# A change to a kernel

A Trainium2 kernel in raw Bass. Each change is traced through the code before it is run; then its result is given, and at the end why.

## The inputs

From the reference program:

~~~python
kernel_name = 'mk_seq_postln_d4_jaxref_r8_20bae8'
~~~

The reference program's inputs, by name, type and shape:

~~~text
L0_attn_x: float32 [4, 512, 128]
L0_attn_Wq: float32 [1024, 128]
L0_attn_Wk: float32 [1024, 128]
L0_attn_Wv: float32 [1024, 128]
L0_attn_Wa: float32 [1024, 128]
L0_attn_ba: float32 [1024]
L0_attn_Wb: float32 [16, 128]
L0_attn_bb: float32 [16]
L0_attn_Wg: float32 [1024, 128]
L0_attn_Wo: float32 [128, 1024]
L0_attn_qcw: float32 [1024, 1, 4]
L0_attn_qcb: float32 [1024]
L0_attn_kcw: float32 [1024, 1, 4]
L0_attn_kcb: float32 [1024]
L0_attn_vcw: float32 [1024, 1, 4]
L0_attn_vcb: float32 [1024]
L0_attn_ln_w: float32 [64]
L0_attn_ln_b: float32 [64]
L0_ffn_w1_w: float32 [512, 128]
L0_ffn_w1_s: float32 [512]
L0_ffn_w2_w: float32 [512, 128]
L0_ffn_w2_s: float32 [512]
L0_ffn_h1_w: float32 [512, 512]
L0_ffn_h1_s: float32 [512]
L0_ffn_h2_w: float32 [512, 512]
L0_ffn_h2_s: float32 [512]
L0_ffn_w3_w: float32 [128, 512]
L0_ffn_w3_s: float32 [128]
L1_attn_Wq: float32 [128, 128]
L1_attn_bq: float32 [128]
L1_attn_Wk: float32 [128, 128]
L1_attn_bk: float32 [128]
L1_attn_Wv: float32 [128, 128]
L1_attn_bv: float32 [128]
L1_attn_Wo: float32 [128, 128]
L1_attn_bo: float32 [128]
L1_attn_Wpk: float32 [128, 128]
L1_attn_bpk: float32 [128]
L1_attn_Wpq: float32 [128, 128]
L1_attn_bpq: float32 [128]
L1_attn_rel_emb: float32 [128, 128]
L1_ffn_t_emb: float32 [4, 128]
L1_ffn_sw1: float32 [128, 256]
L1_ffn_sb1: float32 [256]
L1_ffn_sw3: float32 [128, 256]
L1_ffn_sb3: float32 [256]
L1_ffn_sw2: float32 [256, 128]
L1_ffn_sb2: float32 [128]
L1_ffn_w1: float32 [8, 128, 128]
L1_ffn_b1: float32 [8, 128]
L1_ffn_w2: float32 [8, 128, 128]
L1_ffn_b2: float32 [8, 128]
L2_attn_time_maa_x: float32 [1, 1, 128]
L2_attn_time_maa_w: float32 [1, 1, 128]
L2_attn_time_maa_k: float32 [1, 1, 128]
L2_attn_time_maa_v: float32 [1, 1, 128]
L2_attn_time_maa_r: float32 [1, 1, 128]
L2_attn_time_maa_w1: float32 [128, 128]
L2_attn_time_maa_w2: float32 [4, 32, 128]
L2_attn_time_decay: float32 [1, 1, 128]
L2_attn_time_decay_w1: float32 [128, 64]
L2_attn_time_decay_w2: float32 [64, 128]
L2_attn_time_faaaa: float32 [8, 16]
L2_attn_W_r: float32 [128, 128]
L2_attn_W_k: float32 [128, 128]
L2_attn_W_v: float32 [128, 128]
L2_attn_W_o: float32 [128, 128]
L2_attn_ln_g: float32 [128]
L2_attn_ln_b: float32 [128]
L2_ffn_W: float32 [128, 128]
L2_ffn_b: float32 [128]
L2_ffn_V_r: float32 [128, 32]
L2_ffn_C: float32 [128, 32]
L3_attn_wq: float32 [128, 128]
L3_attn_wk: float32 [128, 128]
L3_attn_wv: float32 [128, 128]
L3_ffn_Ws1: float32 [128, 512]
L3_ffn_bs1: float32 [512]
L3_ffn_Ws2: float32 [256, 128]
L3_ffn_bs2: float32 [128]
L3_ffn_We1: float32 [12, 128, 768]
L3_ffn_be1: float32 [12, 768]
L3_ffn_We2: float32 [12, 384, 128]
L3_ffn_be2: float32 [12, 128]
L3_ffn_Wr: float32 [128, 12]
L3_ffn_br: float32 [12]
~~~

## The kernel

This version passes the check below. Parts that the changes do not touch are left out, as marked.

~~~python
import itertools
from contextlib import ExitStack
import numpy as np
import concourse.bass as bass
from concourse import mybir
F32 = mybir.dt.float32
BF16 = mybir.dt.bfloat16
ALU = mybir.AluOpType
ACT = mybir.ActivationFunctionType
AXX = mybir.AxisListType.X
P = 128
B, T = 4, 512
# ... lines 13 to 52 left out
def layernorm(c, loads):
# ... lines 54 to 60 left out
    with ExitStack() as ctx:
# ... lines 62 to 91 left out
        def _(eng):
            for b in range(B):
                eng.wait_ge(mean, base + b + 1)
                eng.tensor_tensor(D[:, b, :], c.R[:, b, :], c.ps[:, b, :], ALU.subtract).then_inc(centred, 1)
# ... lines 96 to 135 left out
def ternary_ffn(c):
# ... lines 137 to 157 left out
    SPAN, ROW = 64, 256
    c.bands = [[c.nc.dram_tensor(f"da_bands{i}{j}", (UNITS * P * ROW,), F32, kind="Internal").ap() for j in range(2)] for i in range(2)]
    with ExitStack() as ctx:
# ... lines 161 to 184 left out
        def _(eng):
# ... lines 186 to 199 left out
            def last(b):
                eng.wait_ge(act_done, acts["gelu", b, 1, HT - 1])
                for k in range(HT):
                    mm = eng.matmul(c.ps[:, 4, :], w3[:, k, :], H3[:, k, :], start=k == 0, stop=k == HT - 1)
                mm.then_inc(tiles, 1)
            eng.wait_ge(loaded, 16 * len(pairs))
            for b in range(B):
                for m in ORDER:
                    if m == 3 and b:
                        last(b - 1)
# ... lines 210 to 214 left out
            last(B - 1)
# ... lines 216 to 371 left out
def routed_ffn(c):
# ... lines 373 to 386 left out
    with ExitStack() as ctx:
# ... lines 388 to 454 left out
        def _(eng):
            eng.wait_ge(s["scattered"], 16 * 2 * NT)
            for i, (first, last) in enumerate(FETCH):
                if i:
                    eng.wait_ge(s["fetched"], 16 * i)
                eng.dma_start(XS[:, first:last, :], slots[first * P:last * P, :].rearrange("(j p) x -> p j x", p=P)).then_inc(s["fetched"], 16)
# ... lines 461 to 612 left out
        def _(eng):
# ... lines 614 to 635 left out
            eng.tensor_tensor(part[:, 0, :], top[:, 1, :], top[:, 0, :], ALU.subtract).then_inc(s["gap"], 1)
# ... lines 637 to 646 left out
            step(eng.tensor_tensor(begins[:, :], ends[:, :], count[:, :], ALU.subtract))
            step(eng.tensor_tensor(upto[:, :, :], upto[:, :, :], each[:, :, :], ALU.subtract))
# ... lines 649 to 723 left out
def rwkv_attention(c):
# ... lines 725 to 732 left out
    with ExitStack() as ctx:
# ... lines 734 to 949 left out
        def _(eng):
            def x(b):
                return c.X[:, b, PAD:PAD + T]
            def shift(b):
                eng.tensor_tensor(xx[:, :], c.X[:, b, PAD - 1:PAD + T - 1], x(b), ALU.subtract).then_inc(chain, 1)
# ... lines 955 to 985 left out
            def centre(b):
                eng.wait_ge(ym, b + 1)
                eng.wait_ge(yo, 2 * b + 1)
                eng.tensor_tensor(centred[:, :], Y[:, :], TAIL, ALU.subtract).then_inc(yc, 1)
# ... lines 990 to 1059 left out
UNITS = QT * QUAD
def rotary_attention(c):
    d = c.dram
    NITER = B * GROUPS
    SIDES, PARTS, ROWS = 2, 3, 64
# ... lines 1065 to 1070 left out
    names = ("loaded", "projected", "multiplied", "pooled", "cast", "split", "written", "packed0", "packed1", "packed2", "scores",
             "maxima", "turned", "kept", "parted", "shifts", "tscores", "exps", "mixed", "tokens", "values",
# ... lines 1073 to 1079 left out
    with ExitStack() as ctx:
# ... lines 1081 to 1084 left out
        F = c.sb("ra_F", [P, SIDES, T], ctx)
        split = bf16("ra_split", [P, SIDES, PARTS, T], ctx)
# ... lines 1087 to 1132 left out
        def _(eng):
            def write_queries(b):
                eng.wait_ge(s["split"], b * SIDES + 1)
                for part, first, times in REPEATED:
                    eng.dma_start(parts[b % 2][0, first:first + times].rearrange("i p t -> p i t"),
                                  split[:, 0, part, :].unsqueeze(1).to_broadcast([P, times, T])).then_inc(s["written"], 16)
            def write_keys(b):
                eng.wait_ge(s["split"], b * SIDES + 2)
                for first, count in CYCLED:
                    eng.dma_start(parts[b % 2][1, first:first + count].rearrange("i p t -> p i t"),
                                  split[:, 1, 0:count, :]).then_inc(s["written"], 16)
# ... lines 1144 to 1179 left out
        def _(eng):
            def project(b, i):
                if b >= 2:
                    eng.wait_ge(s["multiplied"], b * NPROJ + i)
                eng.matmul(ps[:, project_bank(b, i), :], W[:, i, :], c.X[:, b, PAD:PAD + T], start=True, stop=True).then_inc(s["projected"], 1)
# ... lines 1185 to 1223 left out
            def transposed(V):
# ... lines 1225 to 1228 left out
                if V >= 3:
                    eng.wait_ge(s["exps"], V - 2)
                eng.matmul(ps[:, tscore_bank(V), :], KS[0:DEPTH, g, h, k * P:(k + 1) * P], QS[0:DEPTH, g, h, :],
                           start=True, stop=True).then_inc(s["tscores"], 1)
            def mix(m, k):
# ... lines 1234 to 1238 left out
                eng.wait_ge(s["exps"], UNITS * m + QUAD * k + QUAD)
# ... lines 1240 to 1295 left out
        def _(eng):
            def high(b, j):
                eng.wait_ge(s["pooled"], 2 * (b * SIDES + j) + 1)
                if b:
                    eng.wait_ge(s["written"], 16 * WRITES * b)
                eng.activation(split[:, j, 0, :], F[:, j, :], ACT.Copy).then_inc(s["cast"], 1)
            def middle(b, j):
                eng.wait_ge(s["pooled"], 2 * (b * SIDES + j) + 2)
                eng.activation(split[:, j, 1, :], F[:, j, :], ACT.Copy).then_inc(s["cast"], 1)
# ... lines 1305 to 1320 left out
            def exponential(m, v):
# ... lines 1322 to 1325 left out
                eng.activation(PT[:, k % 2, h, :], ps[:, tscore_bank(UNITS * m + v), :], ACT.Exp).then_inc(s["exps"], 1)
# ... lines 1327 to 1355 left out
        def _(eng):
            def total(b, j):
                eng.wait_ge(s["multiplied"], b * NPROJ + 2 * j + 2)
                eng.wait_ge(s["split"], (b - 1) * SIDES + SIDES)
                eng.tensor_tensor(F[:, j, :], tmp[:, 2 * j, :], tmp[:, 2 * j + 1, :], ALU.add).then_inc(s["pooled"], 1)
            def rest(b, j):
                eng.wait_ge(s["cast"], 2 * (b * SIDES + j) + 1)
                eng.tensor_tensor(F[:, j, :], F[:, j, :], split[:, j, 0, :], ALU.subtract).then_inc(s["pooled"], 1)
            def last(b, j):
                eng.wait_ge(s["cast"], 2 * (b * SIDES + j) + 2)
                eng.tensor_tensor(split[:, j, 2, :], F[:, j, :], split[:, j, 1, :], ALU.subtract).then_inc(s["split"], 1)
            def part(m):
                eng.wait_ge(s["kept"], m + 1)
                eng.tensor_tensor(shift[:, :], shift[:, :], shifts[:, 0, :], ALU.subtract).then_inc(s["parting"], 1)
# ... lines 1370 to 1372 left out
                eng.tensor_tensor(shifts[:, 2, :], shift[:, :], shifts[:, 1, :], ALU.subtract).then_inc(s["parted"], 1)
            for j in range(SIDES):
                total(1, j)
                rest(1, j)
                last(1, j)
            part(0)
            for m in range(NITER):
# ... lines 1380 to 1388 left out
                if g == 3 and b + 2 < B:
                    last(b + 2, 0)
                    total(b + 2, 1)
                if g == 0 and b and b + 1 < B:
                    last(b + 1, 1)
        @block.vector
        def _(eng):
            def multiply(b, i):
                if b >= 1:
                    eng.wait_ge(s["pooled"], 2 * ((b - 1) * SIDES + i // 2) + 1)
                eng.wait_ge(s["projected"], b * NPROJ + i + 1)
                eng.tensor_tensor(tmp[:, i, :], rope[:, i, :], ps[:, project_bank(b, i), :], ALU.mult).then_inc(s["multiplied"], 1)
            def first_total(j):
                eng.wait_ge(s["multiplied"], 2 * j + 2)
                eng.tensor_tensor(F[:, j, :], tmp[:, 2 * j, :], tmp[:, 2 * j + 1, :], ALU.add).then_inc(s["pooled"], 1)
            def first_rest(j):
                eng.wait_ge(s["cast"], 2 * j + 1)
                eng.tensor_tensor(F[:, j, :], F[:, j, :], split[:, j, 0, :], ALU.subtract).then_inc(s["pooled"], 1)
            def first_last(j):
                eng.wait_ge(s["cast"], 2 * j + 2)
                eng.tensor_tensor(split[:, j, 2, :], F[:, j, :], split[:, j, 1, :], ALU.subtract).then_inc(s["split"], 1)
            def maximum(m, u):
                if u == 0 and m >= 2:
                    eng.wait_ge(s["turned"], m - 1)
                eng.wait_ge(s["scores"], UNITS * m + u + 1)
                eng.tensor_reduce(top[:, m % 2, u:u + 1], ps[:, score_bank(UNITS * m + u), :], AXX, ALU.max, negate=True).then_inc(s["maxima"], 1)
            def invert(b, bank, i, pieces):
                cols = slice(i * T // pieces, (i + 1) * T // pieces)
                eng.wait_ge(s["placed"], 2 * b + 1)
                eng.reciprocal(ratio[:, cols], ps[:, bank, cols]).then_inc(s["divided"], 1)
            def divide(b, bank, pieces):
                eng.wait_ge(s["placed"], 2 * b + 2)
                eng.wait_ge(s["divided"], divided(b) + pieces)
                eng.tensor_tensor(ratio[:, :], ps[:, bank, :], ratio[:, :], ALU.mult).then_inc(s["divided"], 1)
            def finish(b, pieces):
                eng.wait_ge(s["divided"], divided(b) + pieces + 1)
                eng.tensor_tensor(c.R[:, b, :], c.X[:, b, PAD:PAD + T], ratio[:, :], ALU.add)
            eng.wait_ge(s["roped"], 32)
            multiply(0, 0)
            multiply(0, 1)
            first_total(0)
            multiply(0, 2)
            first_rest(0)
            multiply(0, 3)
            first_last(0)
            first_total(1)
            multiply(1, 0)
            first_rest(1)
            multiply(1, 1)
            first_last(1)
            multiply(1, 2)
            multiply(1, 3)
            for m in range(LEAD):
                for u in range(UNITS):
                    maximum(m, u)
            for m in range(NITER):
                b, g = m // GROUPS, m % GROUPS
                for v in range(UNITS):
                    if m + LEAD < NITER:
                        maximum(m + LEAD, v)
                    if g == 0 and b and v in (8, 10, 12, 14):
                        invert(b - 1, SIDE_BANK, (v - 8) // 2, PIECES)
                    if g == 1 and b and v == 8:
                        divide(b - 1, SIDE_BANK, PIECES)
                    if g == 1 and b and v == 10:
                        finish(b - 1, PIECES)
                    if g >= 2 and b + 2 < B and v in (8, 12):
                        multiply(b + 2, 2 * (g - 2) + (v == 12))
            invert(B - 1, 0, 0, 1)
            divide(B - 1, 1, 1)
            finish(B - 1, 1)
def relative_attention(c):
    d, nc = c.dram, c.nc
    SPAN, BAND = 64, 192
    ROW = SPAN + BAND
    WIDE = 3 * SPAN + P
    NITER = B * GROUPS
    TOTAL = NITER * UNITS
    LAST = NITER * QT
    AHEAD, BEHIND, STAGES, RING = 5, 2, 3, 6
    LEAD = AHEAD * QUAD
    PARTS, BLOCKS, ROWS, FIXED, UPPER = 3, 8, 64, 96, 67
    QUERIES, KEYS = range(2)
    SIDES = 2
    CHOSEN, SELECTED, JUMPED = 6, 11, 13
    TABLED = JUMPED + 4 + 4
    CLEARED, BLANKED = 8, 2
    QUERIES_SPLIT, KEYS_SPLIT = 4, 3
    CASTS, POOLED, SIDED, PROJECTED = 5, 7, 3, 4
# ... lines 1478 to 1484 stand in the diff
    PK, PQ = 2, 3
    parts = [nc.dram_tensor(f"da_parts{i}", (SIDES, GROUPS, BLOCKS * QUAD * DH, T), BF16, kind="Internal").ap() for i in range(2)]
    steps = [nc.dram_tensor(f"da_steps{i}", (2 * HEADS, PARTS, T), BF16, kind="Internal").ap() for i in range(2)]
    table_parts = nc.dram_tensor("da_table_parts", (2, BLOCKS, P, BAND), BF16, kind="Internal").ap()
    fixed_parts = nc.dram_tensor("da_fixed_parts", (HEADS, PARTS, BAND), BF16, kind="Internal").ap()
    def skewed(buf, t, half):
        first = (t * QUAD * P + half * 64) * ROW + SPAN
        return bass.AP(buf.tensor, buf.offset + first, [[ROW - 1, 64], [P * ROW, QUAD], [1, BAND]])
    def bf16(name, shape, ctx):
        return ctx.enter_context(nc.sbuf_tensor(name, shape, BF16))
    with ExitStack() as ctx:
        W = c.sb("da_W", [P, 3, P], ctx)
        place = c.sb("da_place", [P, GROUPS, P], ctx)
        bias = c.sb("da_bias", [P, 4], ctx)
        bv = c.sb("da_bv", [P, P], ctx)
        bo = c.sb("da_bo", [P, 1], ctx)
        heads = c.sb("da_heads", [P, HEADS], ctx)
        PT = c.sb("da_PT", [P, 2, QUAD, T], ctx)
        early = PT[:, :, :, :].rearrange("p s h t -> p (s h t)")
        rel = early[:, 0:256].rearrange("p (k x) -> p k x", k=2)
        Wp = early[:, 256:512].rearrange("p (k x) -> p k x", k=2)
        pairs = [(Wp, d["da_Wp"]), (rel, d["da_rel"]), (bias[:, :], d["da_bias"]), (W[:, :, :], d["da_W"]), (heads[:, :], d["da_heads"]),
                 (bv[:, :], d["da_bv"]), (bo[:, :], d["da_bo"]), (place[:, :, :], d["da_place"])]
        AT = bf16("da_AT", [P, HEADS, BAND], ctx)
        Q = bf16("da_Q", [P, 2, GROUPS, QUAD, T], ctx)
        K = bf16("da_K", [P, GROUPS, QUAD, T], ctx)
        QL, QU = Q[:, 0, :, :, :], Q[:, 1, :, :, :]
        packed_ones = 1.0019378662109375
        def operand(tile, first, last):
            return tile[first:last, :, :, :].rearrange("p g h t -> p (g h t)")
        def clear(eng, rows, value):
            eng.memset(rows.bitcast(F32), value).then_inc(s["cleared"], 1)
        def half_ones(eng, half):
            clear(eng, QL[FIXED:P, half * GROUPS // 2:(half + 1) * GROUPS // 2, :, :].rearrange("p g h t -> p (g h t)"), packed_ones)
        def relative_pool_blanks(eng):
            clear(eng, operand(K, ROWS, FIXED), packed_ones)
            clear(eng, operand(K, FIXED, P), 0.0)
            half_ones(eng, 0)
            eng.wait_ge(s["cleared"], 3)
            clear(eng, AT[ROWS:, :, :].rearrange("p h x -> p (h x)"), 0.0)
            eng.wait_ge(s["cleared"], 4)
            half_ones(eng, 1)
        ends = c.sb("da_ends", [P, 1], ctx)
        chosen = c.sb("da_chosen", [P, HEADS], ctx)
        raised = c.sb("da_raised", [P, 2, 2, HEADS], ctx)
        jump = c.sb("da_jump", [2 * HEADS, 1], ctx)
        ps = c.ps
        pkq = early[:, 512:768].rearrange("p (k x) -> p k x", k=2)
        tables = early[:, 768:1152].rearrange("p (k x) -> p k x", k=2)
        fixed = early[0:HEADS, 2048:2240]
        A_table, B_table = tables[:, 0, :], tables[:, 1, :]
        count = [0]
        def relative_tensor_tables(eng):
            eng.wait_ge(s["loaded"], 16 * len(pairs))
            eng.matmul(ps[:, 1, 0:P], Wp[:, 0, :], rel[:, 0, :], start=True, stop=True)
            eng.matmul(ps[:, 1, P:2 * P], Wp[:, 1, :], rel[:, 1, :], start=True, stop=True).then_inc(s["projected"], 1)
            for _ in range(4):
                eng.matmul(ps[:, 3, :], c.ones_mean[:, :], c.R[:, 0, :], start=True, stop=True)
            eng.wait_ge(s["tables"], CHOSEN)
            eng.matmul(ps[0:HEADS, 2, 0:BAND], chosen[:, :], tables[:, 0, :], start=True, stop=True).then_inc(s["projected"], 1)
            for _ in range(4):
                eng.matmul(ps[:, 3, :], c.ones_mean[:, :], c.R[:, 0, :], start=True, stop=True)
        def relative_vector_tables(eng, b):
            def table(ins):
                count[0] += 1
                ins.then_inc(s["tables"], 1)
            def settled():
                eng.wait_ge(s["tables"], count[0])
            pk, pq = pkq[:, 0, :], pkq[:, 1, :]
            pk_low, pk_up, pq_low, pq_up = pk[:, 0:1], pk[:, P - 1:P], pq[:, P - 1:P], pq[:, 0:1]
            if b == 0:
                table(eng.memset(raised[:, :, :, :], 0.0))
                table(eng.memset(jump[:, :], 0.0))
                eng.wait_ge(s["loaded"], 16 * len(pairs))
                eng.wait_ge(s["projected"], 1)
                table(eng.tensor_tensor(pkq[:, :, :], ps[:, 1, 0:2 * P].rearrange("p (k x) -> p k x", k=2),
                                        bias[:, PK:PQ + 1].unsqueeze(2).to_broadcast([P, 2, P]), ALU.add))
                settled()
            elif b == 1:
                table(eng.tensor_scalar(chosen[:, :], heads[:, :], pq_low, -scale, ALU.mult, ALU.mult))
                table(eng.tensor_scalar(A_table[:, 0:P], pk, pk_low, None, ALU.subtract))
                table(eng.tensor_scalar(A_table[:, P:], pk_up.to_broadcast([P, BAND - P]), pk_low, None, ALU.subtract))
                assert count[0] == CHOSEN, count
                table(eng.tensor_tensor(ends[:, 0:1], bias[:, Wq:Wq + 1], pq_low, ALU.add))
            elif b == 2:
                table(eng.tensor_scalar(B_table[:, 0:SPAN + 1], pq_up.to_broadcast([P, SPAN + 1]), pq_low, scale, ALU.subtract, ALU.mult))
                table(eng.tensor_scalar(B_table[:, SPAN + 1:], pq[:, 0:P - 1], pq_low, scale, ALU.subtract, ALU.mult))
# ... lines 1572 to 1575 left out
        F = c.sb("da_F", [P, SIDES, T], ctx)
        split = bf16("da_split", [P, SIDES, PARTS, T], ctx)
# ... lines 1578 to 1586 left out
        wide = c.sb("da_wide", [P, UNITS, 32], ctx)
# ... lines 1588 to 1608 left out
        def projections(b, i):
            return TABLE_PRODUCTS + PROJECTED * b + i
# ... lines 1611 to 1629 left out
        def wide_tile(t):
            return wide[:, t * QUAD:(t + 1) * QUAD, :].rearrange("p h c -> p (h c)")
        def copied(eng, U):
            eng.wait_ge(s["probs_s" if U % 2 else "probs_v"], U // 2 + 1)
        @block.sync
        def _(eng):
# ... lines 1636 to 1638 left out
            def write_queries(m):
                b, g = m // GROUPS, m % GROUPS
                eng.wait_ge(s["pooled"], POOLED * b + QUERIES_SPLIT)
                buf, at = group(m, QUERIES)
                rows = slice(g * QUAD * DH, (g + 1) * QUAD * DH)
                for part, first, times in REPEATED:
                    dst = bass.AP(buf, at + first * BLOCK, [[T, QUAD * DH], [BLOCK, times], [1, T]])
                    eng.dma_start(dst, split[rows, QUERIES, part, :].unsqueeze(1).to_broadcast([QUAD * DH, times, T])).then_inc(s["written"], 16)
                if g == 0:
                    eng.wait_ge(s["pooled"], POOLED * (b + 1))
                    eng.dma_start(steps[b % 2], step_split[:, :, :]).then_inc(s["written"], 16)
            def write_keys(m):
                b, g = m // GROUPS, m % GROUPS
                eng.wait_ge(s["pooled"], POOLED * b + KEYS_SPLIT)
                buf, at = group(m, KEYS)
                rows = slice(g * QUAD * DH, (g + 1) * QUAD * DH)
                for first, count in CYCLED:
                    dst = bass.AP(buf, at + first * BLOCK, [[T, QUAD * DH], [BLOCK, count], [1, T]])
                    eng.dma_start(dst, split[rows, KEYS, 0:count, :]).then_inc(s["written"], 16)
            def pack(m):
# ... lines 1659 to 1663 left out
                for tile, side in ((K, KEYS), (QL, QUERIES)):
# ... lines 1665 to 1681 left out
            def write_bands(j):
                M, t = j // QT, j % QT
                eng.wait_ge(s["ab_copied"], (j + 1) * QUAD)
# ... lines 1685 to 1705 left out
            eng.wait_ge(s["emptied"], 1)
# ... lines 1707 to 1735 left out
        def _(eng):
            def prepared(b, i, w):
                bank = ps[:, prepared_bank(b, i), :]
                eng.matmul(bank, W[:, w, :], c.X[:, b, PAD:PAD + T], start=True, stop=True).then_inc(s["projected"], 1)
            def steps_up(b):
# ... lines 1741 to 1744 left out
                for side in (QUERIES, KEYS):
                    mm = eng.matmul(bank, raised[:, side, :, :].rearrange("p k h -> p (k h)"), F[:, side, :],
                                    start=side == QUERIES, stop=side == KEYS)
                mm.then_inc(s["projected"], 1)
            def tokens(b):
# ... lines 1750 to 1752 left out
                mm.then_inc(s["projected"], 1)
            def band(v):
# ... lines 1755 to 1759 left out
                if v >= 2:
                    eng.wait_ge(s["ab_copied"], v - 1 if v < LEAD else v)
# ... lines 1762 to 1764 left out
            def score(U):
# ... lines 1766 to 1768 left out
                first, edge, last = t * P, (t + 1) * P, (t + 1) * P + SPAN
                at, at_lo, at_hi = slice(first, edge), slice(first, first + 64), slice(first + 64, edge)
                if u == 0:
                    eng.wait_ge(s["wide"], doubled(m))
# ... lines 1773 to 1775 left out
                if U >= 3:
                    eng.wait_ge(s["exps"], U - 2)
                eng.matmul(bank[:, 0:edge], QL[:, g, h, at], K[:, g, h, 0:edge], start=True, stop=False)
                if t < QT - 1:
                    eng.matmul(bank[:, last:], QU[:, g, h, at], K[:, g, h, last:], start=False, stop=False)
                    eng.matmul(lo[:, edge:last], QU[:, g, h, at_lo], K[:, g, h, edge:last], start=False, stop=False)
                    eng.matmul(hi[:, edge:last], QL[:, g, h, at_hi], K[:, g, h, edge:last], start=False, stop=False)
# ... lines 1783 to 1786 left out
            def turn(U):
                eng.wait_ge(s["exps"], U + 1)
# ... lines 1789 to 1793 left out
            def mix(S, blocks):
                m, t = S // QT, S % QT
                b, g = m // GROUPS, m % GROUPS
                if blocks[0] == 0:
                    if t == 0:
                        eng.wait_ge(s["sided"], SIDED * (b + 1))
                        if m:
                            eng.wait_ge(s["normed"], m)
# ... lines 1802 to 1810 left out
            def invert(m):
                eng.wait_ge(s["wide"], widened(m))
                if m:
                    eng.wait_ge(s["added_up"], m + 1)
# ... lines 1815 to 1819 left out
            def put(m):
                eng.wait_ge(s["normed"], m + 1)
# ... lines 1822 to 1828 left out
            eng.wait_ge(s["emptied"], 1)
            for v in range(LEAD):
                band(v)
            eng.wait_ge(s["blanked"], BLANKED)
            score(0)
            score(1)
            for m in range(NITER + 1):
                b, g = m // GROUPS, m % GROUPS
                for u in range(UNITS):
# ... lines 1838 to 1853 left out
                    if g == 0 and b + 1 < B and m < NITER:
                        if u == 11:
                            if m:
                                eng.wait_ge(s["added_up"], m + 1)
# ... lines 1858 to 1863 left out
                    if g == 1 and b + 1 < B and u == 0:
                        eng.wait_ge(s["cast"], CASTS * (b + 1) + 3)
                        tokens(b + 1)
        @block.scalar
        def _(eng):
            def pack_tables():
# ... lines 1870 to 1879 left out
                eng.wait_ge(s["emptied"], 1)
# ... lines 1881 to 1884 left out
            def high(b, j):
# ... lines 1886 to 1888 left out
                eng.activation(split[:, j, 0, :], F[:, j, :], ACT.Copy).then_inc(s["cast"], 1)
            def keep_steps(b):
                eng.wait_ge(s["projected"], projections(b, 3))
                src = ps[0:2 * HEADS, prepared_bank(b, 2), :]
                if b == 0:
                    eng.wait_ge(s["tables"], JUMPED)
                eng.activation(step, src, ACT.Identity, bias=jump[:, 0:1])
                eng.activation(step_split[:, 0, :], src, ACT.Identity, bias=jump[:, 0:1]).then_inc(s["cast"], 1)
            def middle(b, j, after):
                eng.wait_ge(s["pooled"], POOLED * b + after)
                eng.activation(split[:, j, 1, :], F[:, j, :], ACT.Copy).then_inc(s["cast"], 1)
            def band(v):
                j, h = v // QUAD, v % QUAD
                if h == 0 and j >= STAGES:
                    eng.wait_ge(s[f"wrote{j % STAGES}"], 32 * (j // STAGES))
                eng.wait_ge(s["ab"], v + 1)
                eng.activation(AB[:, j % STAGES, h, :, :], ps[:, band_bank(v), 0:2 * BAND].rearrange("p (k x) -> p k x", k=2), ACT.Copy)\
                   .then_inc(s["ab_copied"], 1)
            def exponential(U):
                m, u = U // UNITS, U % UNITS
                eng.wait_ge(s["maxima"], 2 * U + 2)
                if U >= 2:
                    eng.wait_ge(s["probs_t"], U - 1)
                if u == 0 and m >= 2:
                    eng.wait_ge(s["inverted"], m - 1)
                eng.activation(E[:, U % 2, :], ps[:, score_bank(U), :], ACT.Exp, bias=top[:, u:u + 1],
                               accum_out=total[:, m % 2, u:u + 1]).then_inc(s["exps"], 1)
            def copy(U):
                S, h = U // QUAD, U % QUAD
                eng.wait_ge(s["probs_t"], U + 1)
                if S >= 2:
                    eng.wait_ge(s["mixed"], S - 1)
                eng.activation(PT[:, S % 2, h, :], ps[:, 2 + U % 2, :], ACT.Copy).then_inc(s["probs_s"], 1)
            def keep(m):
                eng.wait_ge(s["wide_t"], m + 1)
                if m:
                    eng.wait_ge(s["normed"], m)
                eng.activation(IT[:, :], ps[:, SIDE_BANK, :], ACT.Copy).then_inc(s["wide_c"], 1)
            for j in range(SIDES):
                high(0, j)
            keep_steps(0)
            middle(0, KEYS, 1)
            middle(0, QUERIES, 2)
            pack_tables()
            blank = c.X[:, 0, PAD + T:PAD + T + SPAN].unsqueeze(1).to_broadcast([P, RING * QUAD, SPAN])
            units = across[:, 0:RING * QUAD * WIDE].rearrange("p (u x) -> p u x", x=WIDE)
            eng.activation(units[:, :, 0:SPAN], blank, ACT.Copy)
            eng.activation(across[:, RING * QUAD * WIDE:], c.X[:, 0, PAD + T:PAD + T + SPAN], ACT.Copy)
            for half in range(2):
                corner = units[64 - 64 * half:128 - 64 * half, :, SPAN + (P + SPAN) * half:2 * SPAN + (P + SPAN) * half]
                eng.activation(corner, blank[64 - 64 * half:128 - 64 * half, :, :], ACT.Copy)\
                   .then_inc(s["blanked"], 1)
            for v in range(LEAD):
                band(v)
            for m in range(NITER + 1):
                b, g = m // GROUPS, m % GROUPS
                for u in range(UNITS):
                    U = m * UNITS + u
                    if m < NITER:
                        exponential(U)
                        if U + LEAD < TOTAL:
                            band(U + LEAD)
                    if U and U % 2 == 0 and U <= TOTAL:
                        copy(U - 1)
                    if m and u == 3:
                        keep(m - 1)
                    if g == 0 and b + 1 < B and m < NITER:
                        if u in (13, 14):
                            high(b + 1, u - 13)
                        if u == 15:
                            keep_steps(b + 1)
                    if g == 1 and b + 1 < B and u < 2:
                        middle(b + 1, KEYS if u == 0 else QUERIES, u + 1)
        @block.gpsimd
        def _(eng):
            def less(b, j, cast):
                eng.wait_ge(s["cast"], CASTS * b + cast)
                eng.tensor_tensor(F[:, j, :], F[:, j, :], split[:, j, 0, :], ALU.subtract).then_inc(s["pooled"], 1)
            def last(b, j, cast):
                eng.wait_ge(s["cast"], CASTS * b + cast)
                eng.tensor_tensor(split[:, j, 2, :], F[:, j, :], split[:, j, 1, :], ALU.subtract).then_inc(s["pooled"], 1)
# ... lines 1970 to 1979 stand in the diff
                eng.tensor_copy(step_split[:, 1, :], step).then_inc(s["pooled"], 1)
                eng.wait_ge(s["pooled"], POOLED * b + 6)
                eng.tensor_tensor(step_split[:, 2, :], step, step_split[:, 1, :], ALU.subtract).then_inc(s["pooled"], 1)
            def double(m):
                g = m % GROUPS
                eng.wait_ge(s[f"packed{m % 2}"], 16 * PACKS * (m // 2 + 1))
                eng.tensor_copy(QU[0:ROWS, g, :, :].rearrange("p h t -> p (h t)").bitcast(F32),
                                QL[0:ROWS, g, :, :].rearrange("p h t -> p (h t)").bitcast(F32)).then_inc(s["wide"], 1)
            prepare(0)
            complete(0)
            for m in range(3):
                double(m)
            for m in range(NITER):
                b, g = m // GROUPS, m % GROUPS
                if g == 0 and b + 1 < B:
                    prepare(b + 1)
                    complete(b + 1)
                if m + 3 < NITER:
                    double(m + 3)
                eng.wait_ge(s["inverted"], m + 1)
                if m:
                    eng.wait_ge(s["wide_t"], m)
                eng.tensor_copy(wide[:, :, :], inverse[:, :].unsqueeze(2).to_broadcast([P, UNITS, 32])).then_inc(s["wide"], 1)
        @block.vector
        def _(eng):
            def table(ins):
                count[0] += 1
                ins.then_inc(s["tables"], 1)
            def settled():
                eng.wait_ge(s["tables"], count[0])
            def queries(b):
                eng.wait_ge(s["projected"], projections(b, 1))
                if b:
                    eng.wait_ge(s["pooled"], POOLED * b)
                eng.tensor_scalar(F[:, QUERIES, :], ps[:, prepared_bank(b, 0), :], ends[:, 0:1], scale, ALU.add, ALU.mult).then_inc(s["sided"], 1)
            def keys(b):
                eng.wait_ge(s["projected"], projections(b, 2))
                eng.tensor_scalar(F[:, KEYS, :], ps[:, prepared_bank(b, 1), :], bias[:, Wk:Wk + 1], None, ALU.add).then_inc(s["sided"], 1)
            def values(b):
                eng.wait_ge(s["projected"], projections(b, 4))
                if b >= 2:
                    eng.wait_ge(s["mixed"], QT * GROUPS * (b - 1))
                eng.tensor_tensor(V[:, b % 2, :, 0:P], ps[:, prepared_bank(b, 3), :].rearrange("p (k x) -> p k x", k=QT),
                                  bv[:, :].unsqueeze(1).to_broadcast([P, QT, P]), ALU.add).then_inc(s["sided"], 1)
            def three(fp32, split):
                table(eng.tensor_copy(split(0), fp32))
                settled()
                table(eng.tensor_tensor(fp32, fp32, split(0), ALU.subtract))
                settled()
                table(eng.tensor_copy(split(1), fp32))
                settled()
                table(eng.tensor_tensor(split(2), fp32, split(1), ALU.subtract))
            def maximum(U):
                m, u, b, g, t, h = where(U)
                bank = ps[:, score_bank(U), :]
                first, last = max(t * P - SPAN, 0), min(t * P + P + SPAN, T)
                skip = first - (t * P - SPAN)
                eng.wait_ge(s["scores"], U + 1)
                eng.tensor_tensor(bank[:, first:last], bank[:, first:last], window[:, slot(U), skip:skip + last - first],
                                  ALU.add).then_inc(s["maxima"], 1)
                eng.wait_ge(s["maxima"], 2 * U + 1)
                eng.tensor_reduce(top[:, u:u + 1], bank, AXX, ALU.max, negate=True).then_inc(s["maxima"], 1)
            def copy(U):
                S, h = U // QUAD, U % QUAD
                eng.wait_ge(s["probs_t"], U + 1)
                if S >= 2:
                    eng.wait_ge(s["mixed"], S - 1)
                eng.tensor_copy(PT[:, S % 2, h, :], ps[:, 2 + U % 2, :]).then_inc(s["probs_v"], 1)
            def invert(m):
                eng.wait_ge(s["exps"], (m + 1) * UNITS)
                if m:
                    eng.wait_ge(s["wide"], widened(m - 1))
                eng.reciprocal(inverse[:, :], total[:, m % 2, :]).then_inc(s["inverted"], 1)
            def norm(m):
                eng.wait_ge(s["wide_c"], m + 1)
                eng.wait_ge(s["mixed"], (m + 1) * QT)
                if m:
                    eng.wait_ge(s["placed"], m)
                eng.tensor_tensor(ON[:, :], ps[:, MIX_BANK, :], IT[:, :], ALU.mult).then_inc(s["normed"], 1)
            def add(m):
                b = m // GROUPS
                eng.wait_ge(s["placed"], m + 1)
                eng.tensor_tensor(c.R[:, b, :], c.R[:, b, :], ps[:, SIDE_BANK, :], ALU.add).then_inc(s["added_up"], 1)
            table(eng.tensor_scalar(raised[:, QUERIES, 0, :], heads[:, :], A_table[:, P:P + 1], None, ALU.mult))
            table(eng.tensor_scalar(raised[:, KEYS, 1, :], heads[:, :], B_table[:, 0:1], None, ALU.mult))
            assert count[0] == SELECTED, count
            eng.wait_ge(s["projected"], TABLE_PRODUCTS)
            table(eng.tensor_copy(fixed[:, :], ps[0:HEADS, 2, 0:BAND]))
            settled()
            table(eng.tensor_copy(jump[0:HEADS, :], fixed[:, P:P + 1]))
            assert count[0] == JUMPED, count
            queries(0)
# ... lines 2072 to 2078 stand in the diff
            eng.memset(V[:, :, :, P:], 0.0).then_inc(s["cleared"], 1)
            values(0)
            eng.wait_ge(s["pooled"], POOLED)
            eng.memset(window[64:128, :, 0:SPAN], 0.0)
            eng.memset(window[0:64, :, SPAN + P:], 0.0)
            eng.tensor_scalar(c.R[:, :, :], c.X[:, :, PAD:PAD + T], bo[:, 0:1], None, ALU.add).then_inc(s["added_up"], 1)
            eng.wait_ge(s["added_up"], 1)
            for m in range(NITER + 1):
                b, g = m // GROUPS, m % GROUPS
                for u in range(UNITS):
                    U = m * UNITS + u
                    if m < NITER:
                        maximum(U)
                    if U >= 2 and U % 2 == 0 and U <= TOTAL:
                        copy(U - 2)
                    if m and u == 0:
                        invert(m - 1)
                    if m and u == 6:
                        norm(m - 1)
                    if m and u == 10:
                        add(m - 1)
                    if g == 0 and b + 1 < B and m < NITER:
                        if u == 12:
                            queries(b + 1)
                        if u == 13:
                            keys(b + 1)
                    if g == 1 and b + 1 < B and u == 1:
                        values(b + 1)
def delta_attention(c):
    d = c.dram
    M = 8
    CP = 32
    NC = T // CP
    CH = 16
    SB = 8
    NP = B * M
    DK = 64
    XC = 2 * CH
    TAPS = PAD + 1
    I = 32
    GR, GP = 4, NP // 4
    UPDATES = (6, 7, 0, 1)
    TURNED = ((2, 3), (4, 4))
    ACROSS = (2, 3)
    LAST_KEYS = range(1, NP // 2, 2)
    BEGUN = 7
    REPEATS = 5
    GC = 2 * SB * CP + SB
    names = ("loaded", "staged_k", "staged_q", "staged_v", "prepared", "beta_ps", "beta", "proj", "evac", "kq", "g", "gt", "kt", "ktc",
             "chain", "y", "w", "t", "wc", "upd", "decayed", "state", "o", "centred", "gate_ps",
             "gate", "var", "log", "scaled", "normed", "wo", "wo_copied", "transposed", "prefix", "prep", "whole",
             "abc", "begun", "halves", "laid")
    s = {n: c.nc.alloc_semaphore(name="dl_" + n) for n in names}
    with ExitStack() as ctx:
        taps = [c.sb(f"dl_taps_{n}", [P, TAPS, M * P], ctx) for n in "kqv"]
        Wa = c.sb("dl_Wa", [P, M * P], ctx)
        Wg = c.sb("dl_Wg", [P, M * P], ctx)
        Wo = c.sb("dl_Wo", [P, M, P], ctx)
        Wb = c.sb("dl_Wb", [P, B, P], ctx)
        vec = c.sb("dl_vec", [P, 4 * M + 3], ctx)
        sums = c.sb("dl_sums", [P, 2, P], ctx)
        parity = c.sb("dl_parity", [P, 2 + GR], ctx)
        beta = c.sb("dl_beta", [P, T + CP], ctx)
        nbeta = c.sb("dl_nbeta", [P, T + CP], ctx)
        kc = c.sb("dl_kc", [P, 2, NP, CH], ctx)
        kkN = c.sb("dl_kkN", [P, NP, 2, CP], ctx)
        kqN = c.sb("dl_kqN", [P, NP, CP, 2], ctx)
        vN = c.sb("dl_vN", [P, CP, NP], ctx)
        aN = c.sb("dl_aN", [P, CP, NP], ctx)
        KT = c.sb("dl_KT", [P, 2, 2, GR, P], ctx)
        WT = c.sb("dl_WT", [P, GR, P], ctx)
        ST = c.sb("dl_ST", [P, NP, DK], ctx)
        Abc = c.sb("dl_Abc", [P, 2, 2, NP, I], ctx)
        GX = c.sb("dl_GX", [P, 2, 2 * GR, GR, XC // 2], ctx)
        Gflat = c.sb("dl_G", [P, GC * 4], ctx)
        G = Gflat[:, 0:2 * CP * CP].rearrange("p (x t) -> p x t", t=CP)
        own = Gflat[:, :].rearrange("p (b y) -> p b y", y=GC)[:, :, 0:2 * SB * CP].rearrange("p b (t s) -> p b t s", s=2 * CP)[:, :, :, 0:SB]
        aT = c.sb("dl_aT", [P, 2, I, 2, SB + 1], ctx)
        first_one = c.sb("dl_first_one", [P, I, 2, SB + 1], ctx)
        F = c.sb("dl_F", [P, 2, I, 2, SB + 1], ctx)
# ... lines 2159 to 2227 left out
        def _(eng):
            def project(m, first, last, fresh):
                for i in range(first, last):
# ... lines 2231 to 2243 left out
            def products_of_keys(m):
                eng.wait_ge(s["kq"], m + 1)
                eng.wait_ge(s["evac"], (m + 1) * PROJ)
                eng.sem_inc(c.past, 1)
# ... lines 2248 to 2266 left out
            def middle(n, e):
                j = 2 * n + e
                eng.wait_ge(s["w"], 2 * j + 1)
                eng.sem_inc(c.past, 1)
# ... lines 2271 to 2274 left out
                eng.sem_inc(c.past, 1)
                for swap in range(2):
                    if swap:
                        eng.wait_ge(s["y"], 6 * j + 5)
                        eng.sem_inc(c.past, 1)
# ... lines 2280 to 2300 left out
            def boundary(n, e):
                j4 = 8 * n + 4 * e
                def next_start(r):
                    eng.wait_ge(s["state"], j4 + max(r + 1, 2 * e))
                    eng.sem_inc(c.past, 1)
                    start(1 - e, r)
                def update(g, k, h, r):
                    rows, cols = slice(32 * r, 32 * r + 32), slice(DK * h, DK * h + DK)
                    at = (2 * g + k) * DK
                    last = (g, k, h) == (GR - 1, 1, 1)
                    mm = eng.matmul(ps[cols, UPDATES[r], at:at + DK], KT[rows, e, k, g, cols],
                                    WT[rows, g, DK * (h ^ k):DK * (h ^ k) + DK], start=False, stop=(g, k) == (GR - 1, 1))
                    if last:
                        mm.then_inc(s["upd"], 1)
                eng.wait_ge(s["w"], 4 * n + 2 * e + 2)
                eng.sem_inc(c.past, 1)
# ... lines 2317 to 2323 left out
                eng.sem_inc(c.past, 1)
# ... lines 2325 to 2330 left out
                if e == 1:
                    eng.wait_ge(s["gt"], 2 * n + 3)
                    eng.sem_inc(c.past, 1)
                    later_products(n + 1)
            def centre(n):
                eng.wait_ge(s["o"], 2 * n + 2)
                eng.sem_inc(c.past, 1)
# ... lines 2338 to 2351 left out
            def out(n):
                eng.wait_ge(s["normed"], n + 1)
                eng.sem_inc(c.past, 1)
# ... lines 2355 to 2412 left out
            eng.sem_inc(c.past, 1)
            later_products(0)
            eng.sem_inc(s["y"], GR)
# ... lines 2416 to 2423 left out
        def _(eng):
            scale = float(DK) ** -0.5
            def evacuate(m, first, last):
                for i in range(first, last):
# ... lines 2428 to 2507 left out
            def scale_decays(m, e):
# ... lines 2509 to 2511 left out
                for t in range(CH):
                    ins = eng.activation(FB[:, e, :, t // SB, t % SB], F[:, e, :, t // SB, t % SB], ACT.Copy, scale=beta_now[:, 1, t:t + 1])
                ins.then_inc(s["prep"], 1)
            def halves(n):
                eng.wait_ge(s["transposed"], 6 * n + 6)
                eng.activation(half[:, :, :], F[:, :, :, 0, SB], ACT.Copy).then_inc(s["halves"], 1)
# ... lines 2518 to 2566 left out
        def _(eng):
# ... lines 2568 to 2585 left out
            def accumulate(m, e):
                at = 2 * m + e + 1
                flat = "p i u t -> p (i u t)"
                eng.tensor_tensor_scan(F[:, e, :, :, :].rearrange(flat), aT[:, e, :, :, :].rearrange(flat), first_one[:, :, :, :].rearrange(flat),
                                       0.0, ALU.mult, ALU.add).then_inc(s["transposed"], 1)
                eng.wait_ge(s["transposed"], 3 * at - (0 if e or m == 0 else 1))
                eng.tensor_tensor(whole[:, e, :], F[:, e, :, 0, SB], F[:, e, :, 1, SB], ALU.mult).then_inc(s["prefix"], 1)
# ... lines 2593 to 2595 left out
            def prepare_first(e):
# ... lines 2597 to 2604 left out
                eng.tensor_tensor(FB[:, e, :, :, :], F[:, e, :, :, 0:SB],
                                  half_of(nbeta, 0, e).rearrange("p (u t) -> p u t", t=SB).unsqueeze(1).to_broadcast([P, I, 2, SB]), ALU.mult)\
                   .then_inc(s["prep"], 1)
            def inputs(j, e, u, at):
# ... lines 2609 to 2611 left out
                eng.tensor_tensor(queries, Y[:, times, :][:, 1::2, :].rearrange("p t i -> p i t"), F[:, e, :, u, 1:], ALU.mult)
# ... lines 2613 to 2627 left out
            def middle(n, e):
# ... lines 2629 to 2633 left out
                eng.tensor_tensor(ahead, ahead, F[:, e, :, 1, SB].unsqueeze(2).to_broadcast([P, I, SB]), ALU.mult).then_inc(s["begun"], 1)
# ... lines 2635 to 2696 left out
            def norm(n):
# ... lines 2698 to 2701 left out
                eng.scalar_tensor_tensor(Q[:, :].rearrange("p (m x) -> p x m", m=M), D[:, :].rearrange(by_row, m=M), vec[:, LB:LB + 1],
                                         gate[:, :, :].rearrange("p t n -> p (t n)").rearrange(by_row, m=M), ALU.add, ALU.mult)\
                   .then_inc(s["normed"], 1)
# ... lines 2705 to 2885 left out
~~~

## The check

Each version is built for the chip and then run in the instruction-level simulator with its race detector on. The run must end, and the outputs must be finite and agree with the reference within bounds. A version can fail by a data race, a semaphore race, a deadlock, NaN or inf, wrong values, a read of memory that it has not written, or a refusal by the build. The simulator fills memory that was never written with NaN and refuses most reads of bytes that still belong to an earlier tile. The race detector takes semaphore waits and drains, with what follows from them, as order. Queue order serves between TensorE's matmuls and transposes, except in the row-tile case below; on another engine it does not order a compute instruction's write after an earlier compute instruction's read, whatever the distance. It also counts as data races, when nothing orders them, two engines on one PSUM bank and 32-partition quadrant, reads included; two matmuls from different row tiles of one tiling mode into one bank and quadrant; and two Pool instructions in which different Q7 cores both read or both write the same 16 partitions, the cores being counted from each operand's start partition. A wait on an engine's compute instruction covers its earlier compute instructions. Most reads of SBUF or PSUM bytes last written under another tensor's name are refused, padding included.

## Change 1, to the kernel above

~~~diff
--- before.py
+++ after.py
@@ -1478,7 +1478,7 @@
     TABLE_PRODUCTS = 2
     names = ("loaded", "written", "packed0", "packed1", "wrote0", "wrote1", "wrote2", "windows0", "windows1", "projected", "ab", "cleared",
              "scores", "probs_t", "mixed", "wide_t", "placed", "tables", "sided", "maxima", "probs_v", "inverted",
-             "normed", "added_up", "cast", "ab_copied", "exps", "probs_s", "wide_c", "pooled", "wide", "blanked", "emptied")
+             "normed", "added_up", "cast", "ab_copied", "exps", "probs_s", "wide_c", "pooled", "wide", "blanked", "emptied", "halved")
     s = {n: c.sem("da_" + n) for n in names}
     scale = (DH * 3) ** -0.5
     Wq, Wk, Wv = range(3)
@@ -1970,10 +1970,18 @@
             def prepare(b):
                 eng.wait_ge(s["projected"], projections(b, 3))
                 less(b, KEYS, 2)
-                less(b, QUERIES, 2)
+                if b:
+                    less(b, QUERIES, 2)
+                else:
+                    eng.wait_ge(s["halved"], 1)
+                    eng.sem_inc(s["pooled"], 1)
             def complete(b):
                 last(b, KEYS, 4)
-                last(b, QUERIES, 5)
+                if b:
+                    last(b, QUERIES, 5)
+                else:
+                    eng.wait_ge(s["halved"], 2)
+                    eng.sem_inc(s["pooled"], 1)
                 eng.wait_ge(s["cast"], CASTS * b + 3)
                 eng.tensor_tensor(step, step, step_split[:, 0, :], ALU.subtract).then_inc(s["pooled"], 1)
                 eng.wait_ge(s["pooled"], POOLED * b + 5)
@@ -2072,7 +2080,12 @@
             keys(0)
             three(tables[:, :, :], lambda i: table_split[:, :, i, :])
             settled()
+            eng.wait_ge(s["projected"], projections(0, 3))
+            eng.wait_ge(s["cast"], 1)
+            eng.tensor_tensor(F[:, QUERIES, :], F[:, QUERIES, :], split[:, QUERIES, 0, :], ALU.subtract).then_inc(s["halved"], 1)
             three(fixed[:, :], lambda i: fixed_split[:, i, :])
+            eng.wait_ge(s["cast"], CASTS)
+            eng.tensor_tensor(split[:, QUERIES, 2, :], F[:, QUERIES, :], split[:, QUERIES, 1, :], ALU.subtract).then_inc(s["halved"], 1)
             assert count[0] == TABLED, count
             clear(eng, BT[ROWS:, :, :].rearrange("p h x -> p (h x)"), 0.0)
             eng.memset(operand(QU, ROWS, P).bitcast(F32), 0.0).then_inc(s["emptied"], 1)
~~~

### Trace

1. Hunks in order.
- Hunk 1 adds the semaphore name "halved" to `names` of `relative_attention`.
- Hunk 2 (GpSimd): for b = 0, `less(0, QUERIES, 2)` becomes a wait `halved >= 1` and `sem_inc(pooled, 1)`; `last(0, QUERIES, 5)` becomes a wait `halved >= 2` and `sem_inc(pooled, 1)`. The waits `cast >= 2` and `cast >= 5` of those two calls go with them. Trips b = 1 to 3 keep their code.
- Hunk 3 (VectorE): two subtracts. V1 rewrites `F[:, QUERIES, :]` after `projected >= 5` and `cast >= 1`. V2 writes `split[:, QUERIES, 2, :]` after `cast >= 5`. Each raises `halved`.

2. Semaphore values for b = 0. `projections(0, 3)` = 2 + 4·0 + 3 = 5. `cast`: `high(0, 0)` 1, `high(0, 1)` 2, `keep_steps(0)` 3, `middle(0, KEYS, 1)` 4, `middle(0, QUERIES, 2)` 5, which agrees with CASTS = 5. `pooled` before the change: less KEYS 1, less QUERIES 2, last KEYS 3, last QUERIES 4, the step subtract 5, the copy 6, the last subtract 7, which agrees with POOLED = 7. After the change increments 2 and 4 come from `sem_inc`, and the total is still 7, so batch 1 starts at 8 and batch 3 ends at 28 as before.

3. New name and operands. One more semaphore; the total in use is left out. V1 is fp32 minus bf16 into fp32, V2 is fp32 minus bf16 into bf16, all SBUF, all from partition 0, so both inputs start in one quadrant. The vector `three` and the rotary `first_rest` have that form, and VectorE computes in fp32 internally. No SBUF or PSUM space is added. Both operands are legal.

4. Is V1 ordered against the earlier users of `F[:, QUERIES, :]`? The writer is `queries(0)` on VectorE. `settled()` waits on `tables` for the last instruction of `three(tables…)`, issued after `queries(0)`, and a wait on an engine's compute instruction covers its earlier compute instructions. The reader `high(0, 0)` also writes `split[:, 0, 0, :]` and raises `cast` to 1; V1 waits for that. The reader `steps_up(0)` on TensorE is the third projection of batch 0 (`prepared_bank(b, 2)` is what `keep_steps` reads after `projections(b, 3)`), so `projected >= 5` covers it. All three are closed by printed waits.

5. Is V2 ordered? It reads `split[:, QUERIES, 1, :]`, written by `middle(0, QUERIES, 2)`, which is `cast` 5. It reads `F[:, QUERIES, :]` from V1; the `settled()` calls inside `three(fixed…)` wait on later vector instructions and cover V1. `fixed` was written before the `settled()` that precedes the `jump` copy. V1 and V2 do not use `table`, so `count[0] == TABLED` holds at 13 + 4 + 4 = 21.

6. Can the engines wait on each other for ever? VectorE at V1 needs `projected >= 5` (needs `queries(0)`, `keys(0)`, `raised`, all issued earlier) and `cast >= 1`. GpSimd: less KEYS needs `cast >= 2`, then `halved >= 1` from V1. ScalarE: `middle(0, KEYS, 1)` needs `pooled >= 1`, `middle(0, QUERIES, 2)` needs `pooled >= 2`, then `cast` 5 frees V2. `pack_tables()` comes after both middles, so its waits, `emptied` included, do not hold `cast` 5. GpSimd then passes `halved >= 2`, reaches 7, and the vector wait `pooled >= POOLED` clears. No cycle appears in the printed lines.

7. What orders the first `sem_inc` against `less(0, KEYS, 2)`? The GpSimd stream is now: wait `cast >= 2`; `tensor_tensor(F[:, KEYS] …).then_inc(pooled, 1)`; wait `halved >= 1`; `sem_inc(pooled, 1)`. The Trainium skill, "PSUM — Partial Sum Buffer", states that semaphore operations run on the sequencer, which waits only for earlier instructions to be dispatched, so an increment there is no completion signal. Does `halved >= 1` imply that less KEYS finished? V1 depends on `projected >= 5`, `cast >= 1` and `tables`; none of them follows from `pooled`. So the two increments of `pooled` come in either order.

8. Consequence of step 7. ScalarE `middle(0, KEYS, 1)` runs `wait_ge(pooled, 1)` and then reads `F[:, KEYS, :]`. Value 1 can be supplied by the `then_inc` of less KEYS or by the `sem_inc`. That is a wait that different increments can meet. When the `sem_inc` lands first, ScalarE copies `F[:, KEYS, :]` while GpSimd is still subtracting in place. The author moved the work because GpSimd is the slower engine for two-input elementwise work (the Trainium skill, "GPSIMD Engine Reference", gives about twice the VectorE time), so V1 finishing while less KEYS is in flight is a real schedule. The wait `pooled >= 2` of `middle(0, QUERIES, 2)` needs both increments and so does imply V1; that one is sound.

9. The second `sem_inc`. Stream: wait `cast >= 4`; last KEYS `.then_inc(pooled)`; wait `halved >= 2`; `sem_inc(pooled, 1)`. V2 follows `cast` 5, which follows `pooled >= 2` and not 3, so last KEYS is not covered. `write_keys` waits `pooled >= KEYS_SPLIT` = 3 and then DMAs `split[rows, KEYS, 0:count, :]`. Value 3 can come from the `sem_inc` while `split[:, KEYS, 2, :]` is unwritten: the same fault again.

10. `write_queries` waits `pooled >= 4`. The step subtract that raises 5 is issued only after the `sem_inc` has run, and the `sem_inc` follows `halved >= 2`. If last KEYS is outstanding, value 4 needs a later completion on GpSimd, issued after the `sem_inc`. Either way V2 is complete when 4 is reached. The waits at 5, 6 and 7 count all earlier increments and hold.

11. Later trips. `queries(1)` rewrites `F[:, QUERIES]` after `pooled >= 7`, which follows `halved >= 2` and so V2's read. `high(1, j)` has its waits left out; they are unchanged and `pooled` keeps its totals. For b = 1 to 3 every increment of `pooled` is attached to a GpSimd instruction.

12. Weighing. Operands, counts and liveness close. The fault is that `pooled` now takes increments from the GpSimd sequencer and from GpSimd completions with nothing between them. The ambiguity of `pooled >= 1` in `middle(0, KEYS, 1)` is present on every schedule, since no wait or drain orders less KEYS before the `sem_inc`; it is met first, in batch 0. The ambiguity of `pooled >= 3` in `write_keys` comes second. The data race on `F[:, KEYS, :]` is a consequence and depends on which increment lands first, so it ranks below. The forecast is a semaphore race on `pooled`.

Verdict before the run: it fails with a semaphore race (chance of passing: 17 in 100).

### Result

The version failed with a semaphore race.

~~~text
SemaphoreRace: Activation (I-24457) waits for semaphore $182 da_pooled >= 1, which can be met by Pool (I-26298) (incremented it to 1) and also by Pool (I-26300) (incremented it to 2): on hardware the wait may pass after either.
~~~

## Trying a fix

Steps 7 and 8 found it: the Activation wait, `da_pooled >= 1`, is `middle(0, KEYS, 1)`; Pool I-26298 is the less KEYS subtract (1), I-26300 the first `sem_inc` (2). Each bare increment needs a wait for the preceding subtract's count, including step 9's second one.

~~~diff
--- before.py
+++ after.py
@@ -1975,4 +1975,5 @@
                 else:
                     eng.wait_ge(s["halved"], 1)
+                    eng.wait_ge(s["pooled"], 1)
                     eng.sem_inc(s["pooled"], 1)
             def complete(b):
@@ -1982,4 +1983,5 @@
                 else:
                     eng.wait_ge(s["halved"], 2)
+                    eng.wait_ge(s["pooled"], 3)
                     eng.sem_inc(s["pooled"], 1)
                 eng.wait_ge(s["cast"], CASTS * b + 3)
~~~

The subtracts now supply counts 1 and 3 before `sem_inc` supplies 2 and 4, so waits at 1 and 3 have one source each. Totals stay at 7 per batch. Neither new wait needs anything issued after it: the less KEYS subtract needs `cast >= 2`, the last KEYS subtract `cast >= 4`. The remaining risk is a fault in left-out lines, such as a wait around `steps_up` or `high`, that the first message hid. Chance of passing: 88 in 100.

The patched version passed the check.

The run confirms that the two waits remove the reported fault and that none the check detects remains; the patched version was not run on a chip. The patch cures the fault and keeps both subtracts on VectorE. It gives up one overlap: GpSimd's sequencer no longer issues the step subtract before `last(0, KEYS, 4)` completes. No run tested the wait on 3 alone.

## Why change 1 failed

The deciding rule is the one that step 7 takes from the Trainium skill, "PSUM — Partial Sum Buffer": dispatch of an earlier instruction is not its completion. In the original kernel the second increment rode on `less(b, QUERIES, 2)`, a later GpSimd engine instruction, and by the check's rule a wait on it covers the earlier one.

A chip is exposed too: if the `sem_inc` lands first, ScalarE can copy `F[:, KEYS, :]` mid-subtract (not run).

The trace in hindsight. Steps 7 and 8 decided it and hold. Recounted: `projections(0, 3)` = 5, `cast` 1 to 5, `pooled` 7 per batch and 28 in all, TABLED 21. The message settles step 12's ranking; step 9's second fault was not reported by a run, and the patched version closes it with its wait on 3. Left-out lines carried step 4 (`steps_up(0)` as third projection), step 6 (its waits), step 9 (`count` of `CYCLED` reaching part 2) and step 11 (`high(1, j)`). Step 8's motive for the change is a guess.

To carry over. For each wait for at least a count, list the increments that can meet it. An increment that the wait does not count must be ordered after the wait or after the increments that it counts. Queue position alone does not order a bare `sem_inc` after the completion of earlier engine instructions of its queue; a wait for their increments before it is one way to do so.
